# A change to a kernel

A Trainium2 kernel in raw Bass. Each change is traced through the code before it is run; then its result is given, and at the end why.

## The inputs

The reference program's inputs, by name, type and shape:

~~~text
x: float32 [4, 512, 256]
ctx_1024: float32 [4, 512, 256]
fside_Bx16xSxS2_0: float32 [4, 16, 512, 512]
fside_SxS2_0: float32 [512, 512]
mask_Bx1xSxS2_ik1: int32 [4, 1, 512, 512]
mask_BxS2_bf0: bool [4, 512]
L0_xattn_Wq: float32 [256, 256]
L0_xattn_Wk: float32 [256, 256]
L0_xattn_Wv: float32 [256, 256]
L0_xattn_Wo: float32 [256, 256]
L0_ffn_Wq: float32 [256, 256]
L0_ffn_bq: float32 [256]
L0_ffn_Wk: float32 [256, 256]
L0_ffn_bk: float32 [256]
L0_ffn_Wv: float32 [256, 256]
L0_ffn_bv: float32 [256]
L0_ffn_Wo: float32 [256, 256]
L0_ffn_bo: float32 [256]
L0_ffn_router_w: float32 [256, 1]
L0_ffn_router_b: float32 [1]
L0_ffn_W1: float32 [4, 256, 1024]
L0_ffn_b1: float32 [4, 1024]
L0_ffn_W2: float32 [4, 1024, 256]
L0_ffn_b2: float32 [4, 256]
L0_ffn_ln1_g: float32 [256]
L0_ffn_ln1_b: float32 [256]
L0_ffn_ln2_g: float32 [256]
L0_ffn_ln2_b: float32 [256]
L1_xattn_Wq: float32 [256, 256]
L1_xattn_bq: float32 [256]
L1_xattn_Wk: float32 [256, 256]
L1_xattn_bk: float32 [256]
L1_xattn_Wv: float32 [256, 256]
L1_xattn_bv: float32 [256]
L1_xattn_Wo: float32 [256, 256]
L1_xattn_bo: float32 [256]
L1_ffn_gate_w: float32 [256, 16]
L1_ffn_gate_b: float32 [16]
L1_ffn_ew1: float32 [16, 256, 512]
L1_ffn_ew3: float32 [16, 256, 512]
L1_ffn_ew2: float32 [16, 512, 256]
L1_ffn_sw1: float32 [2, 256, 512]
L1_ffn_sw3: float32 [2, 256, 512]
L1_ffn_sw2: float32 [2, 512, 256]
~~~

## The kernel

This version passes the check below. Parts that the changes do not touch are left out, as marked.

~~~python
from contextlib import ExitStack
import concourse.bass as bass
from concourse import mybir
from concourse.alu_op_type import AluOpType as ALU
F32 = mybir.dt.float32
F32R = mybir.dt.float32r
BF16 = mybir.dt.bfloat16
I32 = mybir.dt.int32
U32 = mybir.dt.uint32
ACT = mybir.ActivationFunctionType
AX = mybir.AxisListType.X
P = 128
B, S, D, H = 4, 512, 256, 16
# ... lines 14 to 16 left out
NT = N // P
ST = S // P
# ... lines 19 to 47 left out
def steps(eng, step, trips, behind=2, body=4):
# ... lines 49 to 58 left out
def need(eng, sem, value):
    if not isinstance(value, int) or value > 0:
        eng.wait_ge(sem, value)
# ... lines 62 to 68 left out
        self.eng, self.sem, self.base, self.k, self.loop, self.rate = eng, sem, 0, 0, None, 0
# ... lines 70 to 83 left out
class Program:
    def __init__(self, nc, t, out):
        self.nc, self.t, self.out, self.ctx = nc, t, out, ExitStack()
        self.n_sem, self.used = 0, []
    def sem(self, name, ctx=None):
        self.n_sem += 1
        self.used.append(self.nc.alloc_semaphore(f"{name}_{self.n_sem}"))
        return self.used[-1]
# ... lines 92 to 113 left out
        def _(eng):
            for b in range(B):
                eng.dma_start(self.x[:, b * ST:(b + 1) * ST, :], self.t["x"][b].rearrange("(t p) d -> p t d", p=P)).then_inc(s_x[b], 16)
        @block.gpsimd
        def _(eng):
            eng.memset(self.ident[:], 0.0).then_inc(s_c, 1)
            eng.wait_ge(s_c, 1)
            eng.affine_select(out=self.ident[:], in_=self.ident[:], compare_op=ALU.not_equal, fill=1.0,
                              base=0, pattern=[[-1, P]], channel_multiplier=1).then_inc(s_c, 1)
            eng.memset(self.zeros[:], 0.0)
        @block.vector
        def _(eng):
            eng.memset(self.q[AUX:AUX + 1].bitcast(F32), 1.0)
            eng.memset(self.k[AUX:AUX + 1].bitcast(F32), -1e-9)
# ... lines 128 to 130 left out
    def normalise(self, block, chain_sem, s_mv, s_rs, s_z, dst, src, ctx, gain=None, shift=None, before=None, ready=None):
# ... lines 132 to 135 left out
        def _(eng):
# ... lines 137 to 149 left out
            for b in range(B):
                rows = range(b * ST, (b + 1) * ST)
                if gain is None:
                    for n in rows:
                        chain(eng.tensor_scalar(dst[:, n, :], src[:, n, :], mv[:, n, 0:1], rs[:, n:n + 1],
                                                ALU.subtract, ALU.mult))
                else:
                    if b == 0:
                        ready(eng)
                    for n in rows:
                        chain(eng.scalar_tensor_tensor(out=dst[:, n, :], in0=src[:, n, :], scalar=mv[:, n, 0:1], in1=gain[:],
                                                       op0=ALU.subtract, op1=ALU.mult))
                    chain.wait()
                    for n in rows:
                        chain(eng.scalar_tensor_tensor(out=dst[:, n, :], in0=dst[:, n, :], scalar=rs[:, n:n + 1], in1=shift[:],
                                                       op0=ALU.mult, op1=ALU.add))
# ... lines 166 to 172 left out
    def norm_and_transpose(self, block, ctx, bank, banks, src, nat, featT, before=None):
        s_ch, s_mv, s_rs, s_z, s_tr, s_ev = (self.sem(n, ctx) for n in ("s_ch", "s_mv", "s_rs", "s_z", "s_tr", "s_ev"))
        rs = self.normalise(block, s_ch, s_mv, s_rs, s_z, nat, src, ctx, before=before)
        def tensor(eng, tenant_gone=None):
# ... lines 177 to 187 left out
        def _(eng):
            self.deviations(eng, s_mv, s_rs, rs)
# ... lines 190 to 195 left out
    def project(self, src, nat, qT, kvT, context, wq, wk, wv, bq, bk, bv, q_scale, QS, KS, VS, VW, mask=None, common=None, first=False, ring=None):
        nc = self.nc
        with ExitStack() as ctx:
# ... lines 199 to 229 left out
            with nc.Block() as block:
# ... lines 231 to 311 left out
                def _(eng):
# ... lines 313 to 321 left out
                    for n, (x, c, m) in enumerate(jobs):
                        eng.wait_ge(s_p, n + 1)
                        need(eng, s_lo, n - 1)
                        eng.tensor_scalar(whole[:, n % 2, :], pj[:, n % 4, :], bias[:, x, m:m + 1], q_scale if x == 0 else 1.0,
                                          ALU.add, ALU.mult).then_inc(s_t, 1)
# ... lines 327 to 336 left out
                        if common is not None and n % ST == ST - 1:
# ... lines 338 to 340 left out
                            eng.tensor_scalar(low[:, b], pad[:, b], 3.0e38, 10.0, ALU.mult, ALU.mult).then_inc(s_low, 1)
                            eng.wait_ge(s_low, b + 1)
                            eng.scalar_tensor_tensor(out=com[:, b], in0=am[:], scalar=-0.5,
                                                     in1=low[:, b].unsqueeze(1).to_broadcast([P, ST, S]), op0=ALU.mult, op1=ALU.add)\
                               .then_inc(s_com, 1)
                @block.scalar
                def _(eng):
                    for n in range(len(jobs)):
                        if n == n_first:
                            take(eng)
                        eng.wait_ge(s_t, n + 1)
                        need(eng, s_st[n % 4], stored[n % 4][n])
                        eng.copy(hi[:, n % 4, :], rows_of(n)).then_inc(s_hi, 1)
                @block.gpsimd
                def _(eng):
                    eng.memset(V[:, :, :, DK:VW], 1.0).then_inc(s_pad, 1)
                    if ring is not None:
                        rq, rk = ring
                        eng.wait_ge(s_pad, 1)
                        eng.memset(rq[AUX:SHIFT].bitcast(F32), 0.0).then_inc(s_pad, 1)
                        eng.wait_ge(s_pad, 2)
                        eng.memset(rk[AUX:SHIFT].bitcast(F32), 0.0).then_inc(s_pad, 1)
                        eng.wait_ge(s_pad, 3)
                        eng.memset(rk[SHIFT:SHIFT + 1].bitcast(F32), -1.0)
# ... lines 365 to 392 left out
    def finish_group(self, eng, pB, rec, O, g, s_b, s_r, s_n):
# ... lines 394 to 398 left out
        eng.tensor_tensor(O[:, b * ST:(b + 1) * ST, h * DK:(h + GROUP) * DK].rearrange("p t (h d) -> p t h d", d=DK),
                          o[:, :, :, 0:DK], rec[:].to_broadcast([P, ST, GROUP, DK]), ALU.mult).then_inc(s_n, 1)
    def attention_turned(self, QS, KS, VS, VW, O, mask=None, common=None, side=None):
        nc = self.nc
        with ExitStack() as ctx:
# ... lines 404 to 422 left out
            names = ("s_s", "s_x", "s_nm", "s_pad", "s_p", "s_t", "s_ea", "s_ed", "s_o", "s_oc", "s_b", "s_r", "s_n", "s_m")
            s_s, s_x, s_nm, s_pad, s_p, s_t, s_ea, s_ed, s_o, s_oc, s_b, s_r, s_n, s_m = (self.sem(n, ctx) for n in names)
# ... lines 425 to 432 left out
            with nc.Block() as block:
                @block.sync
                def _(eng):
# ... lines 436 to 453 left out
                    for i in range(NBH):
                        if i % 2 == 1 and i + 3 < NBH:
                            pair = (i + 3) // 2
                            need(eng, s_s, 8 * (pair - 1))
# ... lines 458 to 469 left out
                def _(eng):
                    if not per_group:
                        for i in range(NBH):
                            slot, turn = bias_of(i)
                            b = i // H
                            if i % H == 0:
                                eng.wait_ge(s_c[b % 2], 16 * (b // 2 + 1))
                            eng.wait_ge(s_f[slot], 16 * (turn + 1))
                            eng.tensor_tensor(M[:, slot], C[:, b % 2], M[:, slot], ALU.subtract).then_inc(s_m, 1)
                @block.tensor
                def _(eng):
                    def scores(i, qt):
# ... lines 482 to 490 left out
                        eng.matmul(pS[:, qt % 2, :], of, by, start=True, stop=True).then_inc(s_s, 1)
# ... lines 492 to 531 left out
                def _(eng):
# ... lines 533 to 536 left out
                    for i in range(NBH + BEHIND + GROUP):
                        if i < NBH:
# ... lines 539 to 545 left out
                            for qt in range(ST):
                                eng.wait_ge(s_s, 4 * i + qt + 1)
                                eng.tensor_tensor_reduce(X[:, i % 3, qt, :], pS[:, qt % 2, :], M[:, slot, qt, :],
                                                         2.0 if mask is None else 1.0, HIGHEST if mask is None else LOWEST,
                                                         ALU.add if mask is None else ALU.mult, ALU.min if mask is None else ALU.max,
                                                         mx[:, i % 3, qt:qt + 1]).then_inc(s_x, 1)
                            if mask is not None:
                                eng.wait_ge(s_x, 4 * (i + 1))
                                eng.tensor_scalar(nm[:, i % 3, :], mx[:, i % 3, :], -1.0, None, ALU.mult).then_inc(s_nm, 1)
# ... lines 555 to 591 left out
    def attention_direct(self, QS, KS, VS, VW, O, ring):
        nc = self.nc
        LAG = 6
        with ExitStack() as ctx:
# ... lines 596 to 607 left out
            names = ("s_s", "s_x", "s_pad", "s_nt", "s_nc", "s_t", "s_e", "s_o", "s_oc", "s_b", "s_r", "s_n")
            s_s, s_x, s_pad, s_nt, s_nc, s_t, s_e, s_o, s_oc, s_b, s_r, s_n = (self.sem(n, ctx) for n in names)
# ... lines 610 to 612 left out
            with nc.Block() as block:
# ... lines 614 to 640 left out
                def _(eng):
                    def scores(i, qt):
# ... lines 643 to 647 left out
                        eng.matmul(pS[:, qt % 2, :], q[0:AUX + 1, slot, j, qt * P:(qt + 1) * P], k[0:AUX + 1, slot, j, :],
                                   start=True, stop=True).then_inc(s_s, 1)
# ... lines 650 to 695 left out
                def _(eng):
                    eng.memset(pO[:], 0.0).then_inc(s_pad, 1)
                    for i in range(LAST):
                        if i < NBH:
                            pair, j = divmod(i, 2)
                            if j == 0:
                                need(eng, s_nt, pair - 1)
                            for qt in range(ST):
                                eng.wait_ge(s_s, 4 * i + qt + 1)
                                eng.tensor_reduce(nm[:, pair % 2, j * ST + qt:j * ST + qt + 1], pS[:, qt % 2, :], AX, ALU.min).then_inc(s_x, 1)
                        g, kt = divmod(i - LAG - GROUP, GROUP)
                        if kt == 1 and 0 < g <= NG:
                            self.finish_group(eng, pB, rec, O, g - 1, s_b, s_r, s_n)
# ... lines 709 to 731 left out
    def output(self, O, wo, bo, base, dst):
        nc = self.nc
        with ExitStack() as ctx:
# ... lines 735 to 738 left out
            py = self.ps("py", [P, 4, 512], ctx)
            s_w, s_tr, s_ev, s_y, s_a, s_b = (self.sem(n, ctx) for n in ("s_w", "s_tr", "s_ev", "s_y", "s_a", "s_b"))
            with nc.Block() as block:
                @block.sync
                def _(eng):
                    eng.dma_start(w[:], wo.rearrange("(k p) n -> p k n", p=P)).then_inc(s_w, 16)
                    if bo is not None:
                        eng.dma_start(brow[:], bo.partition_broadcast(P)).then_inc(s_w, 16)
                @block.tensor
                def _(eng):
# ... lines 749 to 758 left out
                    for b in range(B):
# ... lines 760 to 762 left out
                        for j in range(ST):
                            n = b * ST + j
                            need(eng, s_a, n - 3)
# ... lines 766 to 768 left out
                            ins.then_inc(s_y, 1)
                @block.scalar
                def _(eng):
                    for n in range(B * KD):
                        b, k = divmod(n, KD)
                        eng.wait_ge(s_tr, n + 1)
                        need(eng, s_y, (b - 1) * ST)
                        eng.copy(OT[:, b % 2, k, :], bank[:, n % 4, :]).then_inc(s_ev, 1)
                @block.vector
                def _(eng):
                    if bo is not None:
                        eng.wait_ge(s_w, 32)
                        for b in range(B):
                            rows = slice(b * ST, (b + 1) * ST)
                            eng.tensor_tensor(dst[:, rows, :], base[:, rows, :], brow[:].unsqueeze(1).to_broadcast([P, ST, D]),
                                              ALU.add).then_inc(s_b, 1)
                        eng.wait_ge(s_b, B)
                    src = base if bo is None else dst
                    for n in range(NT):
                        eng.wait_ge(s_y, n + 1)
                        eng.tensor_tensor(dst[:, n, :], src[:, n, :], py[:, n % 4, 0:D], ALU.add).then_inc(s_a, 1)
    def route_top1(self, src, xx, gain, shift, slot, tile_expert, XS):
        nc, t = self.nc, self.t
        with ExitStack() as ctx:
# ... lines 793 to 811 left out
            s_ch2, s_id = self.sem("s_ch2", ctx), self.sem("s_id", ctx)
            with nc.Block() as block:
                @block.sync
                def _(eng):
                    for dst, srcd in ((grow, gain), (brow, shift), (rb, t["L0_ffn_router_b"])):
                        eng.dma_start(dst[:], srcd.partition_broadcast(P)).then_inc(s_w, 16)
                    eng.dma_start(rw[:], t["L0_ffn_router_w"].rearrange("d o -> (d o)").partition_broadcast(P)).then_inc(s_w, 16)
                    eng.wait_ge(s_id, 3)
                    eng.dma_start(XS.rearrange("(p r) d -> p r d", p=P), blank[:]).then_inc(s_zero, 16)
# ... lines 821 to 823 left out
                def _(eng):
                    self.deviations(eng, s_mv, s_rs, rs)
                @block.vector
                def _(eng):
# ... lines 828 to 832 left out
                    for n in range(NT):
                        do(eng.tensor_tensor_reduce(junk[:, n, :], xx[:, n, 0:D], rw[:], 1.0, 0.0, ALU.mult, ALU.add, key[:, n:n + 1]))
# ... lines 835 to 864 left out
                    then(eng.tensor_tensor(w[:], w[:], oh[:], ALU.mult))
# ... lines 866 to 877 left out
                def _(eng):
                    eng.wait_ge(s_c, 5)
                    eng.wait_ge(s_oh, 1)
                    rhs = ohb[:].rearrange("p e n -> p (e n)")
                    eng.matmul(ps[:, 0, 0:E0 * NT], tri[:], rhs, start=True, stop=True)
                    eng.matmul(ps[:, 1, 0:E0 * NT], ones[:], rhs, start=True, stop=True).then_inc(s_p, 1)
                @block.gpsimd
                def _(eng):
                    eng.iota(xx[:, :, D:ROW].bitcast(I32), pattern=[[P, NT], [0, 1]], base=0, channel_multiplier=1).then_inc(s_id, 1)
                    eng.memset(blank[:, :, 0:D], 0.0).then_inc(s_id, 1)
                    eng.iota(blank[:, :, D:ROW].bitcast(I32), pattern=[[1, L0_SLOTS // P], [0, 1]], base=N,
                             channel_multiplier=L0_SLOTS // P).then_inc(s_id, 1)
# ... lines 890 to 902 left out
    def top1_tiles(self, tile_expert, XS, YS):
        nc, t = self.nc, self.t
        MF = FF0 // P
        with ExitStack() as ctx:
# ... lines 907 to 916 left out
            py = self.ps("py", [P, 2, 512], ctx)
            s_x, s_xt, s_h, s_hv, s_ha, s_y, s_yb = (self.sem(n, ctx) for n in ("s_x", "s_xt", "s_h", "s_hv", "s_ha", "s_y", "s_yb"))
# ... lines 919 to 921 left out
            with nc.Block() as block:
                @block.sync
                def _(eng):
                    def step(at):
                        i, u, par = at.i, at.half, at.odd
                        if inside(i, L0_TILES):
                            need(eng, s_y, i - 3)
# ... lines 929 to 941 left out
                def _(eng):
                    def step(at):
                        i, par = at.i, at.odd
                        a = at.back(1)
                        if inside(a.i, L0_TILES):
                            eng.wait_ge(s_h, a.i * 2 + 1)
                            need(eng, s_y, a.i - 1)
                            for m in range(MF // 2):
                                ins = eng.activation(hT[:, a.odd, m, :], ph[:, a.odd * 2, m * P:(m + 1) * P], ACT.Relu, bias=b1[:, a.slot, m:m + 1])
                            ins.then_inc(s_ha, 1)
                        if inside(i, L0_TILES):
                            eng.wait_ge(s_x, i + 1)
                            need(eng, s_h, (i - 1) * 2)
                            eng.copy(xT[:, par].rearrange("p k n -> p (k n)"), px[:, par, 0:KD * P]).then_inc(s_xt, 1)
                    steps(eng, step, L0_TILES, behind=1)
                @block.gpsimd
                def _(eng):
                    for i in range(L0_TILES):
                        eng.wait_ge(s_yb, i + 1)
                        eng.indirect_dma_start(out=YS, out_offset=bass.IndirectOffsetOnAxis(ap=xs[:, i % 4, D:ROW].bitcast(U32), axis=0),
                                               in_=ys[:, i % 2, :], in_offset=None).then_inc(s_st[i % 2], 16)
                    for s in s_st:
                        eng.wait_ge(s, 16 * L0_TILES // 2)
                @block.vector
                def _(eng):
                    def step(at):
                        i, par = at.i, at.odd
                        a = i - 1
                        if inside(a, L0_TILES):
                            eng.wait_ge(s_y, a + 1)
# ... lines 972 to 974 left out
                        if inside(i, L0_TILES):
                            eng.wait_ge(s_h, i * 2 + 2)
                            need(eng, s_y, i - 1)
# ... lines 978 to 984 left out
                def _(eng):
# ... lines 986 to 994 left out
                    def step(at):
# ... lines 996 to 1000 left out
                        if inside(b.i, L0_TILES):
# ... lines 1002 to 1007 left out
                            ins.then_inc(s_y, 1)
# ... lines 1009 to 1017 left out
    def combine_top1(self, xx, YS, gain, shift, x):
        nc = self.nc
        with ExitStack() as ctx:
# ... lines 1021 to 1023 left out
            s_g = [self.sem("s_g", ctx) for _ in range(B)]
            with nc.Block() as block:
                @block.sync
                def _(eng):
                    for b in range(B):
                        eng.dma_start(y[:, b * ST:(b + 1) * ST, :], YS[b * S:(b + 1) * S].rearrange("(t p) d -> p t d", p=P)).then_inc(s_g[b], 16)
                    eng.dma_start(grow[:], gain.partition_broadcast(P)).then_inc(s_w, 16)
                    eng.dma_start(brow[:], shift.partition_broadcast(P)).then_inc(s_w, 16)
                def before(eng, chain, b):
                    eng.wait_ge(s_g[b], 16)
# ... lines 1034 to 1039 left out
                def _(eng):
                    self.deviations(eng, s_mv, s_rs, rs)
                @block.vector
                def _(eng):
                    eng.wait_ge(s_z, B)
                    eng.tensor_tensor(x[:], x[:], y[:], ALU.add)
# ... lines 1046 to 1052 left out
                def _(eng):
                    take_rows(eng)
# ... lines 1055 to 1058 left out
                def _(eng):
                    def between():
                        if counts:
                            counts.pop(0)(eng)
                    turn_rows(eng)
                    eng.wait_ge(s_zT, KD * B)
                    choose(eng)
                    shared(eng, range(0, 1), lambda: None)
                    counts[:0] = [lambda eng: None] * 3 + [turn]
                    shared(eng, range(1, B), between)
                    while counts:
                        between()
    def top2_gate(self, block, ctx, pt, zT, w_k, oh, lgG, asG):
# ... lines 1072 to 1086 left out
        def _(eng):
            eng.dma_start(gw[:], t["L1_ffn_gate_w"].rearrange("(k p) e -> p k e", p=P)).then_inc(s_w, 16)
            eng.dma_start(gb[:], t["L1_ffn_gate_b"].partition_broadcast(P)).then_inc(s_w, 16)
        @block.gpsimd
        def _(eng):
            eng.iota(rev[:], pattern=[[-1, E1]], base=E1, channel_multiplier=0,
                     allow_small_or_imprecise_dtypes=True).then_inc(s_c, 1)
# ... lines 1094 to 1107 left out
        def _(eng):
            eng.wait_ge(s_d, 1)
            eng.activation(sc[:], tmp[:], ACT.Exp).then_inc(s_e, 1)
        @block.vector
        def _(eng):
# ... lines 1113 to 1125 left out
            then(eng.tensor_tensor(sc[:], sc[:], per_token(m), ALU.mult))
            then(eng.tensor_tensor(sc[:], sc[:], per_expert(gb), ALU.add))
            for k in range(TOPK):
                then(eng.tensor_reduce(m[:], sc[:], AX, ALU.max))
                then(eng.tensor_tensor(tmp[:], sc[:], per_token(m), ALU.is_equal))
                then(eng.tensor_tensor(tmp[:], tmp[:], per_expert(rev), ALU.mult))
                then(eng.tensor_reduce(m[:], tmp[:], AX, ALU.max))
                then(eng.tensor_tensor(oh[:, k], per_expert(rev), per_token(m), ALU.is_equal))
                then(eng.tensor_tensor(tmp[:], oh[:, k], lg[:], ALU.mult))
                then(eng.tensor_reduce(w_k[:, k, :], tmp[:], AX, ALU.add))
                if k + 1 < TOPK:
                    then(eng.scalar_tensor_tensor(out=sc[:], in0=oh[:, k], scalar=LOWEST, in1=sc[:], op0=ALU.mult, op1=ALU.add))
# ... lines 1138 to 1149 left out
    def top2_capacity(self, block, ctx, pt, lgG, asG, oh, scatter):
# ... lines 1151 to 1158 left out
        before = self.sb("before", [P, P], ctx=ctx)
# ... lines 1160 to 1166 left out
        def _(eng):
            do = Chain(eng, s_c)
            do(eng.iota(own[:], pattern=[[N, TOPK], [P, NT]], base=DROP_ROW, channel_multiplier=1,
                        allow_small_or_imprecise_dtypes=True))
            do(eng.iota(e_of[:], pattern=[[0, 1]], base=0, channel_multiplier=1))
            do(eng.memset(before[:], 0.0))
            def near(a, groups):
                do.wait()
                do(eng.affine_select(out=a[:], in_=a[:], compare_op=ALU.not_equal, fill=1.0, base=groups * E1,
                                     pattern=[[-1, P]], channel_multiplier=1))
            for groups in range(1, P // E1):
                near(before, groups)
            do.wait()
            do(eng.tensor_copy(same[:], before[:]))
            for groups in range(0, -(P // E1), -1):
                near(same, groups)
            self.n_setup = do.value()
# ... lines 1184 to 1197 left out
        def _(eng):
# ... lines 1199 to 1205 left out
                eng.wait_ge(s_r, asked + 1 + (0 if i is None else i))
            def count(src, than, op, i=None):
                add(eng.tensor_scalar(t0[:], src[:], than, 0.0, op, ALU.add, accum_out=cnt[:]), i)
            def search(src):
                then(eng.memset(cand[:], 32768.0))
                then(eng.memset(bit[:], 32768.0))
                with eng.Fori(0, BITS) as i:
                    do.enter(i, 3)
                    count(src, cand[:, 0:1], ALU.is_ge, i)
                    then(eng.tensor_scalar(gain[:], total, want[:, 0:1], 0.5, ALU.is_ge, ALU.subtract))
                    then(eng.scalar_tensor_tensor(out=cand[:], in0=gain[:], scalar=bit[:, 0:1], in1=cand[:], op0=ALU.mult, op1=ALU.add))
                    then(eng.tensor_scalar(bit[:], bit[:], 0.5, None, ALU.mult))
                    do.leave(BITS)
                then(eng.tensor_scalar(thr[:], cand[:], -0.5, None, ALU.add))
            bits = lgG[:].rearrange("p h t -> p (h t)").bitcast(I32)
            chosen = asG[:].rearrange("p h t -> p (h t)")
            then(eng.tensor_scalar(flip[:], bits, 31, None, ALU.arith_shift_right))
            then(eng.tensor_scalar(flip[:], flip[:], -2147483648, None, ALU.bitwise_or))
            then(eng.tensor_tensor(flip[:], flip[:], bits, ALU.bitwise_xor))
            then(eng.tensor_scalar(t0[:].bitcast(I32), flip[:], 16, 0xffff, ALU.logical_shift_right, ALU.bitwise_and))
            then(eng.tensor_copy(hi[:], t0[:].bitcast(I32)))
            then(eng.tensor_scalar(t1[:].bitcast(I32), flip[:], 0xffff, None, ALU.bitwise_and))
            then(eng.tensor_copy(lo[:], t1[:].bitcast(I32)))
            then(eng.scalar_tensor_tensor(out=hi[:], in0=hi[:], scalar=1.0, in1=chosen, op0=ALU.add, op1=ALU.mult))
            then(eng.tensor_scalar(hi[:], hi[:], -1.0, None, ALU.add))
            then(eng.memset(want[:], float(CAP)))
            eng.wait_ge(s_c, self.n_setup)
            then(eng.tensor_scalar(e_of[:], e_of[:], E1 - 1, None, ALU.bitwise_and))
            then(eng.tensor_copy(first[:], e_of[:]))
            then(eng.tensor_scalar(first[:], first[:], float(CAP), -1.0, ALU.mult, ALU.add))
            search(hi)
            asked += BITS
            count(hi, thr[:, 0:1], ALU.is_gt)
            asked += 1
            then(eng.tensor_tensor(want[:], want[:], total, ALU.subtract))
            then(eng.tensor_scalar(t1[:], hi[:], thr[:, 0:1], None, ALU.is_equal))
            then(eng.scalar_tensor_tensor(out=lo[:], in0=lo[:], scalar=1.0, in1=t1[:], op0=ALU.add, op1=ALU.mult))
            then(eng.tensor_scalar(lo[:], lo[:], -1.0, None, ALU.add))
            then(eng.tensor_copy(hi[:], t0[:]))
            search(lo)
            asked += BITS
            count(lo, thr[:, 0:1], ALU.is_gt)
            asked += 1
            then(eng.tensor_tensor(want[:], want[:], total, ALU.subtract))
            then(eng.tensor_tensor(hi[:], hi[:], t0[:], ALU.add))
            add(eng.tensor_scalar(lo[:], lo[:], thr[:, 0:1], 0.0, ALU.is_equal, ALU.add, accum_out=cnt[:]))
            asked += 1
            then(eng.tensor_copy(off[:], total))
            zeros = self.zeros[:, 0:2 * P]
            then(eng.tensor_tensor_scan(t1[:], lo[:], zeros, off[:, 0:1], ALU.add, ALU.add))
            then(eng.tensor_scalar(t1[:], t1[:], want[:, 0:1], None, ALU.is_le))
            then(eng.tensor_tensor(t1[:], t1[:], lo[:], ALU.mult))
            then(eng.tensor_tensor(t0[:], hi[:], t1[:], ALU.add))
            add(eng.tensor_reduce(cnt[:], t0[:], AX, ALU.add))
            then(eng.tensor_tensor(off[:], first[:], total, ALU.add))
            then(eng.tensor_tensor_scan(t1[:], t0[:], zeros, off[:, 0:1], ALU.add, ALU.add))
            eng.sem_inc(s_k, 1)
            eng.wait_ge(s_t, 1)
            for x, dst in enumerate((pos, kept)):
                for h in range(2):
                    do(eng.tensor_copy(dst[:].rearrange("p (g h) e -> p h g e", h=2)[:, h],
                                       pt[:, x, h * P:(h + 1) * P].rearrange("p (g e) -> p g e", e=E1)))
            do.wait()
            for k in range(TOPK):
                then(eng.tensor_tensor(tmp[:], oh[:, k], pos[:], ALU.mult))
                then(eng.tensor_reduce(pk[:, k, :], tmp[:], AX, ALU.add))
                then(eng.tensor_tensor(tmp[:], oh[:, k], kept[:], ALU.mult))
                then(eng.tensor_reduce(kk[:, k, :], tmp[:], AX, ALU.add))
            then(eng.tensor_tensor(idx[:], pk[:], own[:], ALU.subtract))
            then(eng.tensor_tensor(idx[:], idx[:], kk[:], ALU.mult))
            then(eng.tensor_tensor(idx[:], idx[:], own[:], ALU.add))
            then(eng.tensor_copy(scatter[:], idx[:]))
            eng.sem_inc(s_ix, 1)
        return parts, s_ix
    def shared(self, block, ctx, z, zT, out, scatter, s_ix, XS, YS):
        t = self.t
        MF = FSH // P
        w1, w3 = (self.sb(n, [P, KD, FSH], ctx=ctx) for n in ("w1", "w3"))
        w2 = self.sb("w2", [P, MF, D], ctx=ctx)
        act, p3c = (self.sb(n, [P, 2, S], ctx=ctx) for n in ("act", "p3c"))
        g = self.sb("g", [P, 2, MF, S], ctx=ctx)
        p1, p3, py = (self.ps(n, [P, 2, 512], ctx) for n in ("p1", "p3", "py"))
        s_w, s_h, s_a, s_g, s_y, s_x, s_zero = (self.sem(n, ctx) for n in ("s_w", "s_h", "s_a", "s_g", "s_y", "s_x", "s_zero"))
        s_s, s_id, s_id2 = (self.sem(n, ctx) for n in ("s_s", "s_id", "s_id2"))
        blank = self.sb("blank", [P, L1_SLOTS // P, ROW], ctx=ctx)
        @block.sync
        def _(eng):
            for w, src in ((w1, t["L1_ffn_sw1"]), (w3, t["L1_ffn_sw3"])):
                for k in range(KD):
                    eng.dma_start(w[:, k].rearrange("p (s f) -> p s f", s=NSH),
                                  src[:, k * P:(k + 1) * P, :].rearrange("s p f -> p s f")).then_inc(s_w, 16)
            eng.dma_start(w2[:], t["L1_ffn_sw2"].rearrange("s (m p) d -> p (s m) d", p=P)).then_inc(s_w, 16)
            eng.wait_ge(s_id, 3)
            eng.dma_start(XS[0:L1_SLOTS].rearrange("(p r) d -> p r d", p=P), blank[:]).then_inc(s_zero, 16)
            eng.dma_start(YS[0:TOPK * N].rearrange("(p r) d -> p r d", p=P),
                          self.zeros[:, 0:D].unsqueeze(1).to_broadcast([P, TOPK * N // P, D])).then_inc(s_zero, 16)
            eng.wait_ge(s_zero, 32)
        def down(eng, c, between):
            for j in range(ST):
                n = c * ST + j
                if j == 0:
                    eng.wait_ge(s_g, (c + 1) * MF)
                need(eng, s_x, n - 1)
                for m in range(MF):
                    ins = eng.matmul(py[:, n % 2, 0:D], g[:, c % 2, m, j * P:(j + 1) * P], w2[:, m, :],
                                     start=(m == 0), stop=(m == MF - 1))
                    if m == MF // 2:
                        between()
                ins.then_inc(s_y, 1)
                between()
        def tensor(eng, batches, between):
            for c in batches:
                if c == 0:
                    eng.wait_ge(s_w, 80)
                for m in range(MF):
                    q = c * MF + m
                    need(eng, s_a, (q - 1) * 2)
                    for w, bank in ((w1, p1), (w3, p3)):
                        for k in range(KD):
                            ins = eng.matmul(bank[:, q % 2, :], w[:, k, m * P:(m + 1) * P], zT[:, k, c * S:(c + 1) * S],
                                             start=(k == 0), stop=(k == KD - 1))
                        if w is w1:
                            between()
                    ins.then_inc(s_h, 1)
                    between()
                if c:
                    down(eng, c - 1, between)
                if c == B - 1:
                    down(eng, c, between)
        @block.scalar
        def _(eng):
            def take(c):
                for j in range(ST):
                    n = c * ST + j
                    eng.wait_ge(s_y, n + 1)
                    eng.copy(out[:, n, :], py[:, n % 2, 0:D]).then_inc(s_x, 1)
            for c in range(B):
                for m in range(MF):
                    q = c * MF + m
                    eng.wait_ge(s_h, q + 1)
                    need(eng, s_g, q - 1)
                    eng.activation(act[:, q % 2, :], p1[:, q % 2, :], ACT.Silu).then_inc(s_a, 1)
                    eng.copy(p3c[:, q % 2, :], p3[:, q % 2, :]).then_inc(s_a, 1)
                if c:
                    take(c - 1)
            take(B - 1)
        def dispatch(eng, k, n):
            if k == 0 and n == 0:
                eng.wait_ge(s_ix, 1)
                eng.wait_ge(s_zero, 32)
            eng.indirect_dma_start(out=XS, out_offset=bass.IndirectOffsetOnAxis(ap=scatter[:, k, n:n + 1], axis=0),
                                   in_=z[:, n, :], in_offset=None).then_inc(s_s, 16)
        @block.gpsimd
        def _(eng):
            eng.iota(z[:, :, D:ROW].bitcast(I32), pattern=[[P, NT], [0, 1]], base=0, channel_multiplier=1).then_inc(s_id, 1)
# ... lines 1361 to 1375 stand in the diff
            eng.wait_ge(s_id2, 1)
# ... lines 1377 to 1382 stand in the diff
        MF = FF1 // P
        NTL = len(CAP_TILES)
        with ExitStack() as ctx:
            w1, w3 = (self.sb(n, [P, 4, KD, FF1], ctx=ctx) for n in ("w1", "w3"))
            w2 = self.sb("w2", [P, 4, MF, D], ctx=ctx)
            xs = self.sb("xs", [P, 4, NTL, ROW], ctx=ctx)
            xT = self.sb("xT", [P, 2, KD, CAP], ctx=ctx)
            act = self.sb("act", [P, 2, CAP], ctx=ctx)
            g = self.sb("g", [P, 2, MF, CAP], ctx=ctx)
            ys = self.sb("ys", [P, 2, NTL, D], ctx=ctx)
            px = self.ps("px", [P, KD, 512], ctx)
            p1 = self.ps("p1", [P, 2, 512], ctx)
            p3 = self.ps("p3", [P, 2, 512], ctx)
            py = self.ps("py", [P, 2, 512], ctx)
            s_x, s_xt, s_h, s_a, s_g, s_y, s_yb = (self.sem(n, ctx) for n in ("s_x", "s_xt", "s_h", "s_a", "s_g", "s_y", "s_yb"))
            s_w = [self.sem("s_w", ctx) for _ in range(4)]
            s_st = [self.sem("s_st", ctx) for _ in range(2)]
            LOADS = (3 + NTL) * 16
            with nc.Block() as block:
                @block.sync
                def _(eng):
                    def step(at):
                        i, u, par = at.i, at.half, at.odd
                        if not inside(i, E1):
                            return
                        need(eng, s_y, (i - 3) * NTL)
                        if i >= 4:
                            eng.wait_ge(s_st[at.odd], (at.half - 1) * 16 * NTL)
                        one = bass.ds(i, 1)
                        for w, src in ((w1, "L1_ffn_ew1"), (w3, "L1_ffn_ew3"), (w2, "L1_ffn_ew2")):
                            eng.dma_start(w[:, at.slot], t[src][one].rearrange("o (k p) f -> p (o k) f", p=P)).then_inc(s_w[at.slot], 16)
                        for j, (s, rows) in enumerate(CAP_TILES):
                            eng.dma_start(xs[0:rows, at.slot, j, :], XS[bass.ds(i * CAP + s, rows), :]).then_inc(s_w[at.slot], 16)
                    for i in range(E1):
                        step(Step(i, i // 2, i % 2, i // 4, i % 4))
                @block.tensor
                def _(eng):
                    def up(at, m):
                        i = at.i
                        need(eng, s_g, i * MF + m - 1)
                        for w, bank in ((w1, p1), (w3, p3)):
                            for k in range(KD):
                                ins = eng.matmul(bank[:, m % 2, 0:CAP], w[:, at.slot, k, m * P:(m + 1) * P], xT[:, at.odd, k, :],
                                                 start=(k == 0), stop=(k == KD - 1))
                        ins.then_inc(s_h, 1)
                    def step(at):
                        i = at.i
                        a, b = at.back(1), at.back(2)
                        if inside(a.i, E1):
                            eng.wait_ge(s_xt, (a.i + 1) * KD)
                            up(a, 0)
                        if inside(b.i, E1):
                            eng.wait_ge(s_g, (b.i + 1) * MF)
                            for j, (s, rows) in enumerate(CAP_TILES):
                                need(eng, s_yb, b.i * NTL + j - 1)
                                for m in range(MF):
                                    ins = eng.matmul(py[0:rows, (b.odd + j) % 2, 0:D], g[:, b.odd, m, s:s + rows], w2[:, b.slot, m, :],
                                                     start=(m == 0), stop=(m == MF - 1))
                                ins.then_inc(s_y, 1)
                        if inside(a.i, E1):
                            for m in range(1, MF - 1):
                                up(a, m)
                        if inside(i, E1):
                            eng.wait_ge(s_w[at.slot], (at.quarter + 1) * LOADS)
                            need(eng, s_xt, i * KD)
                            for k in range(KD):
                                for j, (s, rows) in enumerate(CAP_TILES):
                                    ins = eng.transpose(px[:, k, s:s + rows], xs[0:rows, at.slot, j, k * P:(k + 1) * P],
                                                        self.ident[0:rows, 0:rows])
                                ins.then_inc(s_x, 1)
                        if inside(a.i, E1):
                            up(a, MF - 1)
                    steps(eng, step, E1)
                @block.scalar
                def _(eng):
                    def gate(a, m):
                        if inside(a.i, E1):
                            eng.wait_ge(s_h, a.i * MF + m + 1)
                            need(eng, s_g, a.i * MF + m - 1)
                            eng.activation(act[:, m % 2, :], p1[:, m % 2, 0:CAP], ACT.Silu).then_inc(s_a, 1)
# ... lines 1463 to 1476 left out
                def _(eng):
                    for i in range(E1):
                        for j, (s, rows) in enumerate(CAP_TILES):
                            eng.wait_ge(s_yb, i * NTL + j + 1)
                            eng.indirect_dma_start(out=YS, out_offset=bass.IndirectOffsetOnAxis(ap=xs[0:rows, i % 4, j, D:ROW].bitcast(U32), axis=0),
                                                   in_=ys[0:rows, i % 2, j, :], in_offset=None).then_inc(s_st[i % 2], 16)
                    for s in s_st:
                        eng.wait_ge(s, 16 * NTL * E1 // 2)
                @block.vector
                def _(eng):
                    def gated(i, par, m):
                        eng.wait_ge(s_a, i * MF + m + 1)
                        if m == 0:
                            need(eng, s_y, (i - 1) * NTL)
                        eng.tensor_tensor(g[:, par, m, :], act[:, m % 2, :], p3[:, m % 2, 0:CAP], ALU.mult).then_inc(s_g, 1)
                    def step(at):
# ... lines 1493 to 1496 left out
                        if inside(a, E1):
                            if not isinstance(a, int) or a >= 2:
                                eng.wait_ge(s_st[1 - par], (at.half if par else at.half - 1) * 16 * NTL)
                            for j, (s, rows) in enumerate(CAP_TILES):
                                eng.wait_ge(s_y, a * NTL + j + 1)
# ... lines 1502 to 1506 left out
    def combine_top2(self, w_k, YS, common, x):
        nc = self.nc
        with ExitStack() as ctx:
            y = self.sb("y", [P, NT, TOPK, D], ctx=ctx)
            s_g, s_ch = [self.sem("s_g", ctx) for _ in range(4)], self.sem("s_ch", ctx)
            s_b, s_o = self.sem("s_b", ctx), self.sem("s_o", ctx)
            with nc.Block() as block:
                @block.sync
                def _(eng):
                    for b in range(B):
                        for k in range(TOPK):
                            rows = slice(k * N + b * S, k * N + (b + 1) * S)
                            eng.dma_start(y[:, b * ST:(b + 1) * ST, k, :], YS[rows].rearrange("(t p) d -> p t d", p=P)).then_inc(s_g[b], 16)
                    for b in range(B):
                        eng.wait_ge(s_b, b + 1)
                        eng.dma_start(self.out[b].rearrange("(t p) d -> p t d", p=P), x[:, b * ST:(b + 1) * ST, :]).then_inc(s_o, 16)
                    eng.wait_ge(s_o, 16 * B)
                @block.vector
                def _(eng):
                    do = Chain(eng, s_ch)
                    do(eng.scalar_tensor_tensor(out=x[:], in0=common[:], scalar=1.0 / NSH, in1=x[:], op0=ALU.mult, op1=ALU.add))
                    do.wait()
                    for b in range(B):
                        eng.wait_ge(s_g[b], 16 * TOPK)
                        for k in range(TOPK):
                            for n in range(b * ST, (b + 1) * ST):
                                do(eng.scalar_tensor_tensor(out=x[:, n, :], in0=y[:, n, k, :], scalar=w_k[:, k, n:n + 1], in1=x[:, n, :],
                                                            op0=ALU.mult, op1=ALU.add))
                            do.wait()
                        eng.sem_inc(s_b, 1)
# ... lines 1537 to 1624 left out
~~~

## The check

Each version is built for the chip and then run in the instruction-level simulator with its race detector on. The run must end, and the outputs must be finite and agree with the reference within bounds. A version can fail by a data race, a semaphore race, a deadlock, NaN or inf, wrong values, a read of memory that it has not written, or a refusal by the build. The simulator fills memory that was never written with NaN and refuses most reads of bytes that still belong to an earlier tile. The race detector takes semaphore waits and drains, with what follows from them, as order. Queue order serves between TensorE's matmuls and transposes, except in the row-tile case below; on another engine it does not order a compute instruction's write after an earlier compute instruction's read, whatever the distance. It also counts as data races, when nothing orders them, two engines on one PSUM bank and 32-partition quadrant, reads included; two matmuls from different row tiles of one tiling mode into one bank and quadrant; and two Pool instructions in which different Q7 cores both read or both write the same 16 partitions, the cores being counted from each operand's start partition. A wait on an engine's compute instruction covers its earlier compute instructions. Most reads of SBUF or PSUM bytes last written under another tensor's name are refused, padding included.

## Change 1, to the kernel above

~~~diff
--- before.py
+++ after.py
@@ -1361,15 +1361,13 @@
             eng.memset(blank[:, :, 0:D], 0.0).then_inc(s_id, 1)
             eng.iota(blank[:, :, D:ROW].bitcast(I32), pattern=[[1, L1_SLOTS // P], [0, 1]], base=TOPK * N,
                      channel_multiplier=L1_SLOTS // P).then_inc(s_id, 1)
-            for c in range(B):
+            for c in range(B - 1):
                 for m in range(MF):
                     q = c * MF + m
                     eng.wait_ge(s_a, (q + 1) * 2)
                     need(eng, s_y, (c - 1) * ST)
                     eng.tensor_tensor(g[:, c % 2, m, :], act[:, q % 2, :], p3c[:, q % 2, :], ALU.mult).then_inc(s_g, 1)
-                    if c == B - 1:
-                        dispatch(eng, 0, m)
-            for n in range(MF, NT):
+            for n in range(NT):
                 dispatch(eng, 0, n)
             eng.wait_ge(s_s, 16 * NT)
             eng.iota(z[:, :, D:ROW].bitcast(I32), pattern=[[P, NT], [0, 1]], base=N, channel_multiplier=1).then_inc(s_id2, 1)
@@ -1377,6 +1375,14 @@
             for n in range(NT):
                 dispatch(eng, 1, n)
             eng.wait_ge(s_s, 16 * NT * TOPK)
+        @block.vector
+        def _(eng):
+            c = B - 1
+            for m in range(MF):
+                q = c * MF + m
+                eng.wait_ge(s_a, (q + 1) * 2)
+                need(eng, s_y, (c - 1) * ST)
+                eng.tensor_tensor(g[:, c % 2, m, :], act[:, q % 2, :], p3c[:, q % 2, :], ALU.mult).then_inc(s_g, 1)
         return tensor
     def experts(self, XS, YS):
         nc, t = self.nc, self.t
~~~

### Trace

1. The hunks in order.
 - Hunk 1, Pool queue in `shared`: `for c in range(B)` becomes `range(B - 1)`. The interleaved `dispatch(eng, 0, m)` goes, and one loop `for n in range(NT)` issues all 16 dispatches. This touches `g`, `act`, `p3c`, `s_a`, `s_y`, `s_g` and `s_s`.
 - Hunk 2, Vector queue: a new block does c = 3 with the same body. It reads `act` and `p3c`, writes `g[:, 1, m, :]`, waits on `s_a` and `s_y`, and increments `s_g`.

2. Dispatch counts. Before, indices 0..MF-1 went out inside c = 3 and MF..15 after it. Now 0..15 go out in one run. The first still has k == 0 and n == 0, so it waits for `s_ix >= 1` and `s_zero >= 32`. `s_s` reaches 16 * 16 = 256 before the second iota rewrites the row numbers of `z`. The totals are unchanged.

3. Operands of the new instruction. `g`, `act` and `p3c` are SBUF tensors of [P, 2, ...] with 512 fp32 elements per slice, all starting at partition 0. A Vector `tensor_tensor` on them is legal: one quadrant for both inputs, no PSUM operand, and no new allocation.

4. Values of the c = 3 waits. With q = 3*MF + m, the wait is `s_a >= 2(q+1)`. ScalarE increments twice per q (Silu, then the copy into `p3c`), so both inputs are complete. `need(eng, s_y, 8)` says `down(1)` has finished; that was the last reader of `g` slot 1, since `down` reads `g[:, c % 2]` and each batch adds four to `s_y`. The data for c = 3 is properly guarded.

5. Could the move deadlock? The Vector queue runs `top2_capacity` first, so c = 3 products come after all counts and after `eng.wait_ge(s_t, 1)`. TensorE issues the counts from `between()`.
 - `search` starts at 32768 on 16-bit keys, suggesting 16 rounds. Two searches give 32 counts; two `count` calls and two direct `add` calls give four more. The list also gets 3 empty entries and `turn`, and presumably a closing part that raises `s_t`: about 41.
 - Per batch c = 1 or 2, `tensor` calls `between` 2*MF times in the up loop and 8 times in `down`.
 - With no Vector increment, `s_g` stops at 3*MF. ScalarE passes q = 3*MF+1, `s_a` reaches 2(3*MF+2), and TensorE may issue up to q = 3*MF+3.
 - For MF = 8 that is 24 + 24 + 8 = 56 calls. For MF = 4 it is 16 + 16 + 8, then two columns of `down(2)` before `need(eng, s_x, 9)` stops it: 4 more, 44 calls.
 Either exceeds 41, so no cycle shows. The value of `FSH` and the parts themselves are in lines left out.

6. Who increments `s_g` now? Pool gives one for each q from 0 to 3*MF-1, Vector one for each q from 3*MF to 4*MF-1. Formerly one queue produced them all, so value v meant products 0..v-1 were finished. That reading survives only if Vector's first increment follows Pool's last.

7. Trace the first Vector trip, q = 3*MF. It waits for `s_a >= 2(3*MF+1)`. ScalarE issued that pair after `need(eng, s_g, q - 1)`, which is `s_g >= 3*MF-1`. That value covers Pool products 0..3*MF-2 and leaves q = 3*MF-1 open. With MF = 8: ScalarE at q = 24 needs `s_g >= 23`, while Pool's product for q = 23 is the 24th increment. The `s_y >= 8` wait covers `down(1)`, which waited only for `s_g >= 2*MF` = 16. Neither wait names Pool's last product.

8. Does the earlier Vector code close it through `s_t`? `s_t` must come from TensorE. Its up loop waits on `s_a >= 2(q-1)`, which implies only `s_g >= q-3`. The wait naming Pool's last product is in `down(2)`, `eng.wait_ge(s_g, (c + 1) * MF)` = 3*MF, reached inside batch 3 after its up loop.
 - For MF = 8, batches 1 and 2 already offer 48 `between` slots, so a list of about 41 ends before batch 3. `s_t` then carries no knowledge of Pool's q = 23.
 - For MF = 4, there are 40 slots before `down(2)`, so a 41st entry would fall after that wait and would supply the order. This correction matters because `FSH` is unseen.
 The printed spacing hints at MF = 8: up calls `between` after two 512-column matmuls (1024 columns), and `down` calls it after about MF/2 matmuls of 256 columns, which matches 1024 at MF = 8.

9. Follow MF = 8 to the effect. `s_g` stands at 23. Pool's q = 23 and Vector's q = 24 may both be in flight, and either increment makes 24. Two waits ask for 24: ScalarE at q = 25, and TensorE's `down(2)`. If Vector's increment arrives first, ScalarE overwrites `act[:, 1]` and `p3c[:, 1]` while Pool still reads them for q = 23, and `down(2)` can read `g[:, 0, 7, :]` before Pool wrote it. Vector is normally late after the long searches, yet lateness is not an order. The root is one threshold that different engines' increments can meet.

10. Remaining waits. Later thresholds 25..31 have the same ambiguity until Pool's increment is known. `s_g >= 32` in `down(3)` needs every increment and is sound. Pool's later `s_s` waits and second iota do not involve `s_g`. `s_a` still has a single producer.

11. Weighing. No operand, space or value fault was found, and a deadlock looks unlikely. The leading fault is the unordered pair of increments on `s_g` around 3*MF, Pool's last against Vector's first. The unordered accesses to `act`, `p3c` and `g` are its consequence. The doubt is the unseen MF, since at MF = 4 the placement of the last count could order the pair. The forecast is a semaphore race on `s_g`.

Verdict before the run: it fails with a semaphore race (chance of passing: 17 in 100).

### Result

The version failed with a semaphore race.

~~~text
SemaphoreRace: Activation (I-15704) waits for semaphore $182 s_g_448 >= 24, which can be met by Pool (I-15806) (incremented it to 24) and also by DVE (I-15913) (incremented it to 25): on hardware the wait may pass after either.
~~~

## Trying a fix

Steps 7 to 9 found this. The message's Pool increment to 24 is q = 23, its DVE increment to 25 is q = 24, so MF = 8. Activation's `s_g >= 24` is `need(eng, s_g, q - 1)` at q = 25. Vector must wait for Pool's last increment.

~~~diff
--- before.py
+++ after.py
@@ -1379,4 +1379,5 @@
         def _(eng):
             c = B - 1
+            eng.wait_ge(s_g, c * MF)
             for m in range(MF):
                 q = c * MF + m
~~~

Before Vector's first product only Pool increments `s_g`, so the new wait names Pool's product 23 alone. Every Vector increment then follows all 24 of Pool's, and thresholds 24 to 32 are unambiguous. Pool's products for c = 2 need nothing from Vector's c = 3 products, so the wait adds no cycle. The remaining risk is another fault in left-out lines that the race hid, such as a stall of the Vector queue behind the counts. Chance of passing: 92 in 100.

The patched version passed the check.

The run confirms that ordering DVE's first increment behind Pool's last is enough for the check; the patched version was not run on a chip. The patch cures the fault and keeps DVE's share of the products. It gives up one overlap: DVE's product for q = 24 can no longer run beside Pool's for q = 23. The feared stall behind the counts did not appear.

## Why change 1 failed

The deciding rule comes from the message: a wait that different increments can meet may pass after either. An increment that the wait does not count is safe when it is ordered after the wait, or after the increments that the wait counted. Before the change all 32 increments came from Pool's queue. By the printed code and the reported race, a chip has no order between the two increments of the failing version either; the Trainium skill's architecture page says engines run in parallel and synchronise only through semaphores. Wrong data needs Pool to be late, and that was not run.

The trace in hindsight. The trace's forecast was right, with the right cause; steps 7 and 9 decided it. Step 10 is false in "Later thresholds 25..31": ScalarE's last wait is q - 1 = 30 at q = 31, and `down(3)` asks for 32, so nothing waits for 31. The message settles the open doubt on `MF`: it is 8, so the case of 4 in steps 5 and 8 falls away. The length of the list of counts, "about 41", rested on left-out lines and a guess at `BITS`; the reported race agrees with no order arriving through `s_t`. Step 9's second victim, `down(2)` reading `g[:, 0, 7, :]`, is likely but not named by the message; the patched version closes it too, since `down(2)`'s 24 can now be met by Pool alone.

To carry over. When part of a loop moves to another engine but keeps incrementing the same semaphore, check whether the new producer's first increment is ordered after the old producer's last. If it is not, supply that order with a wait, order the new producer's increments after each wait that they could wrongly meet, or count the two producers on separate semaphores.
